# A change to a kernel

A Trainium2 kernel in Tile. Each change is traced through the code before it is run; then its result is given, and at the end why.

## The inputs

From the reference program:

~~~python
kernel_name = 'mk_seq_postln_d1_jaxref_r4_a7640d'
_drawn_inputs = setup_inputs
def setup_inputs(seed: int=0):
    np.random.seed(seed)
    _w = jnp.asarray
    def _L0_attn_setup():
        import jax, jax.numpy as jnp
        import numpy as np
        B, S, D, H = (2, 512, 512, 16)
        HD = D // H
        key = jax.random.key(seed)
        kx, kq, kk, kv, ko = jax.random.split(key, 5)
        scale = 1.0 / np.sqrt(D)
        return {'x': jax.random.normal(kx, (B, S, D), dtype=jnp.float32), 'wq': jax.random.normal(kq, (D, D), dtype=jnp.float32) * scale, 'wk': jax.random.normal(kk, (D, D), dtype=jnp.float32) * scale, 'wv': jax.random.normal(kv, (D, D), dtype=jnp.float32) * scale, 'wo': jax.random.normal(ko, (D, D), dtype=jnp.float32) * scale}
    _L0_attn_in = _L0_attn_setup()
    def _L0_ffn_setup():
        import jax, jax.numpy as jnp
        import numpy as np
        RANK = 64
        SCALING = 1.0 / RANK
        TEMPERATURE = 1.0
        key = jax.random.key(seed)
        k_x, k_a, k_b, k_w = jax.random.split(key, 4)
        B_, S, D = (4, 512, 512)
        E, R, O = (8, RANK, 512)
        x = jax.random.normal(k_x, (B_, S, D), dtype=jnp.float32)
        A = jax.random.normal(k_a, (E, R, D), dtype=jnp.float32) * (1.0 / np.sqrt(D))
        Bw = jax.random.normal(k_b, (E, O, R), dtype=jnp.float32) * 0.02
        Wr = jax.random.normal(k_w, (E, D), dtype=jnp.float32) * (1.0 / np.sqrt(D))
        br = jnp.zeros((E,), dtype=jnp.float32)
        return {'x': x, 'A': A, 'B': Bw, 'Wr': Wr, 'br': br}
    _L0_ffn_in = _L0_ffn_setup()
    _d = {'L0_attn_x': _L0_attn_in['x'], 'L0_attn_wq': _L0_attn_in['wq'], 'L0_attn_wk': _L0_attn_in['wk'], 'L0_attn_wv': _L0_attn_in['wv'], 'L0_attn_wo': _L0_attn_in['wo'], 'L0_ffn_A': _L0_ffn_in['A'], 'L0_ffn_B': _L0_ffn_in['B'], 'L0_ffn_Wr': _L0_ffn_in['Wr'], 'L0_ffn_br': _L0_ffn_in['br']}
    _x0 = _d['L0_attn_x']
    _d['L0_attn_x'] = jax.random.normal(jax.random.fold_in(jax.random.key(seed), 1), (4, 1024, 512), dtype=_x0.dtype)
    del _x0
    return _d
def setup_inputs(seed=0):
    import zlib
    import numpy as np
    out = dict(_drawn_inputs(seed))
    spreads = {'L0_ffn_br': (0.0, 0.8)}
    factors = {'L0_ffn_A': 8.0, 'L0_ffn_B': 8.0, 'L0_ffn_Wr': 8.0}
    for name, (base, spread) in spreads.items():
        noise = np.random.default_rng([zlib.crc32(name.encode()), seed]).standard_normal(out[name].shape)
        drawn = base * np.exp(spread * noise) if base else spread * noise
        out[name] = jnp.asarray(drawn.astype(out[name].dtype))
    for name, factor in factors.items():
        out[name] = (out[name] * factor).astype(out[name].dtype)
    return out
~~~

## The kernel

This version passes the check below.

~~~python
from contextlib import ExitStack
import concourse.bass as bass
import concourse.tile as tile
from concourse import mybir
from concourse.bass import ts
from concourse.masks import make_identity
from concourse._compat import with_exitstack
F32 = mybir.dt.float32
AF = mybir.ActivationFunctionType
ALU = mybir.AluOpType
AX = mybir.AxisListType
PSUM = bass.MemoryType.PSUM
P = 128
HD = 32
GH = P // HD
TB = 512
EPS = 1e-5
def spread(*lists):
    placed = [((i + 0.5) / len(w), n, f) for n, w in enumerate(lists) for i, f in enumerate(w)]
    return [f for _, _, f in sorted(placed, key=lambda x: x[:2])]
@with_exitstack
def attention_then_experts(
    ctx: ExitStack,
    tc: tile.TileContext,
    x: bass.AP,
    xt: bass.AP,
    wq: bass.AP,
    wk: bass.AP,
    wv: bass.AP,
    wo: bass.AP,
    wa: bass.AP,
    wb: bass.AP,
    wr: bass.AP,
    br: bass.AP,
    out: bass.AP,
    rank: int,
):
    nc = tc.nc
    B, S, D = x.shape
    E = wr.shape[1]
    C = D // P
    NK = S // P
    NB = S // TB
    NT = TB // P
    assert E * rank == D and P % rank == 0
    scaling = 1.0 / rank
    const = ctx.enter_context(tc.tile_pool(name="const", bufs=1))
    p1 = ctx.enter_context(tc.tile_pool(name="p1", bufs=1))
    p2 = ctx.enter_context(tc.tile_pool(name="p2", bufs=2))
    ps_s = ctx.enter_context(tc.tile_pool(name="ps_s", bufs=2, space=PSUM))
    ps_o = ctx.enter_context(tc.tile_pool(name="ps_o", bufs=1, space=PSUM))
    ps_m = ctx.enter_context(tc.tile_pool(name="ps_m", bufs=3, space=PSUM))
    def weight(name, src, eng):
        w = const.tile([P, C, src.shape[1]], F32, tag=name, name=name)
        eng.dma_start(w, src.rearrange("(c p) o -> p c o", p=P))
        return w
    def load_xt(b):
        t = p1.tile([P, C, S], F32, tag="xT", name=f"xT_{b}")
        src = xt[b].rearrange("(c p) s -> p c s", p=P)
        for n in range(NB):
            eng = (nc.sync, nc.scalar)[n % 2] if b == 0 else nc.sync
            eng.dma_start(t[:, :, ts(n, TB)], src[:, :, ts(n, TB)])
        return t
    wq_sb = weight("wq", wq, nc.sync)
    wk_sb = weight("wk", wk, nc.scalar)
    xT = {0: load_xt(0)}
    wv_sb = weight("wv", wv, nc.gpsimd)
    wo_sb = weight("wo", wo, nc.sync)
    wr_sb = weight("wr", wr, nc.gpsimd)
    wa_sb = weight("wa", wa, nc.sync)
    wb_sb = weight("wb", wb, nc.gpsimd)
    br_sb = const.tile([P, E], F32, tag="br", name="br_sb")
    nc.gpsimd.dma_start(br_sb, br.to_broadcast((P, E)))
    ident = const.tile([P, P], F32, tag="ident", name="ident")
    make_identity(nc, ident)
    eps = const.tile([P, 1], F32, tag="eps", name="eps")
    nc.gpsimd.memset(eps, EPS)
    rev = const.tile([P, NT, E], F32, tag="rev", name="rev")
    for e in range(E):
        nc.gpsimd.memset(rev[:, :, e], float(E - e))
    expand = const.tile([E, D], F32, tag="expand", name="expand")
    nc.gpsimd.memset(expand, 1.0)
    nc.gpsimd.affine_select(
        out=expand, in_=expand, compare_op=ALU.is_ge, fill=0.0, base=0, pattern=[[1, D]], channel_multiplier=-rank
    )
    nc.gpsimd.affine_select(
        out=expand, in_=expand, compare_op=ALU.is_ge, fill=0.0, base=rank - 1, pattern=[[-1, D]], channel_multiplier=rank
    )
    units = [(b, g) for b in range(B) for g in range(C)]
    qT, kT, vS, aT = {}, {}, {}, {}
    def project_qk(b, g):
        q_t = p2.tile([P, S], F32, tag="qT", name=f"qT_{b}_{g}")
        k_t = p2.tile([P, S], F32, tag="kT", name=f"kT_{b}_{g}")
        qT[b, g], kT[b, g] = q_t, k_t
        def block(dst, w, n, copy):
            def f():
                ps = ps_m.tile([P, TB], F32, tag="m", name="ps_qk")
                for c in range(C):
                    nc.tensor.matmul(
                        ps, w[:, c, ts(g, P)], xT[b][:, c, ts(n, TB)], start=(c == 0), stop=(c == C - 1)
                    )
                copy(dst[:, ts(n, TB)], ps)
            return f
        return [
            block(dst, w, n, copy)
            for n in range(NB)
            for dst, w, copy in ((q_t, wq_sb, nc.scalar.copy), (k_t, wk_sb, nc.vector.tensor_copy))
        ]
    def project_v(b):
        v_t = p2.tile([P, NK, D], F32, tag="v", name=f"v_{b}")
        vS[b] = v_t
        def row(t):
            def f():
                ps = ps_m.tile([P, TB], F32, tag="m", name="ps_v")
                for c in range(C):
                    nc.tensor.matmul(
                        ps[:, :D], xT[b][:, c, ts(t, P)], wv_sb[:, c, :], start=(c == 0), stop=(c == C - 1)
                    )
                nc.scalar.copy(v_t[:, t, :], ps[:, :D])
            return f
        return [row(t) for t in range(NK)]
    def before(u):
        if u == len(units):
            return []
        b, g = units[u]
        work = project_qk(b, g) + (project_v(b) if g == 0 else [])
        if g == C - 1 and b + 1 < B:
            work.insert(2 * NB, lambda: xT.update({b + 1: load_xt(b + 1)}))
        return work
    def attend(u):
        b, g = units[u]
        den = p2.tile([P, NK, GH], F32, tag="dn", name=f"den_{b}_{g}")
        acc, weights = {}, {}
        def softmax(t, heads):
            rows = [slice(j * HD, (j + 1) * HD) for j in heads]
            tiles = [ps_s.tile([P, NB, TB], F32, tag="s", name="ps_s") for _ in heads]
            for n in range(NB):
                for ps, r in zip(tiles, rows):
                    nc.tensor.matmul(ps[:, n, :], qT[b, g][r, ts(t, P)], kT[b, g][r, ts(n, TB)], start=True, stop=True)
            probs = []
            for ps, j in zip(tiles, heads):
                neg = p2.tile([P, 1], F32, tag="neg", name="neg", bufs=4)
                nc.vector.tensor_reduce(neg, ps, axis=AX.XY, op=ALU.max, negate=True)
                pr = p2.tile([P, NK, P], F32, tag="p", name="probs", bufs=3)
                nc.scalar.activation(
                    pr.rearrange("p k q -> p (k q)"),
                    ps.rearrange("p n q -> p (n q)"),
                    AF.Exp,
                    bias=neg,
                    accum_out=den[:, t, j : j + 1],
                )
                probs.append(pr)
            return probs
        def turn(t, heads, probs):
            for j, pr in zip(heads, probs):
                w = p2.tile([P, NK, P], F32, tag="w", name="weights", bufs=5)
                for i in range(2):
                    ps = ps_m.tile([P, NK // 2, P], F32, tag="m", name="ps_w")
                    for k in range(NK // 2):
                        nc.tensor.transpose(ps[:, k, :], pr[:, i * (NK // 2) + k, :], ident)
                    copy = nc.vector.tensor_copy if i else nc.scalar.copy
                    copy(w[:, ts(i, NK // 2), :], ps)
                weights[t, j] = w
        def combine(t):
            n = t // NT
            if t % NT == 0:
                acc[n] = ps_o.tile([P, NT, P], F32, tag="o", name="ps_acc")
            for k in range(NK):
                for j in range(GH):
                    nc.tensor.matmul(
                        acc[n][j * HD : (j + 1) * HD, t % NT, :],
                        vS[b][:, k, g * P + j * HD : g * P + (j + 1) * HD],
                        weights[t, j][:, k, :],
                        start=(k == 0),
                        stop=(k == NK - 1),
                    )
            if t % NT == NT - 1:
                divide(n)
        def divide(n):
            rec = p2.tile([P, NT, GH], F32, tag="rec", name="rec")
            nc.vector.reciprocal(rec, den[:, ts(n, NT), :])
            wide = p1.tile([P, NT, GH, HD], F32, tag="recT", name="wide")
            nc.gpsimd.tensor_copy(wide, rec.unsqueeze(3).to_broadcast((P, NT, GH, HD)))
            ps = ps_m.tile([P, NT, P], F32, tag="m", name="ps_rec")
            for i in range(NT):
                nc.tensor.transpose(ps[:, i, :], wide[:, i, :, :].rearrange("p h d -> p (h d)"), ident)
            recT = p1.tile([P, NT, P], F32, tag="recT", name="recT")
            nc.scalar.copy(recT, ps)
            if n == 0:
                aT[b, g] = p2.tile([P, S], F32, tag="aT", name=f"aT_{b}_{g}", bufs=5)
            nc.vector.tensor_mul(aT[b, g][:, ts(n, TB)].rearrange("p (t q) -> p t q", q=P), acc[n], recT)
        late = []
        def step(t, heads):
            def f():
                probs = softmax(t, heads)
                if late:
                    finish(*late.pop())
                late.append((t, heads, probs))
            return f
        def finish(t, heads, probs):
            turn(t, heads, probs)
            if heads[-1] == GH - 1:
                combine(t)
        pairs = [(j, j + 1) for j in range(0, GH, 2)]
        return [step(t, heads) for t in range(NK) for heads in pairs] + [lambda: finish(*late.pop())]
    def after(b, n):
        s = {}
        def load():
            s["h"] = p2.tile([P, NT, D], F32, tag="h", name=f"h_{b}_{n}")
            nc.sync.dma_start(s["h"], x[b, ts(n, TB), :].rearrange("(t p) d -> p t d", p=P))
        def stats(t):
            if t == 0:
                s["mv"] = p2.tile([P, NT, 2], F32, tag="mv", name="mv")
            st = p2.tile([P, 6], F32, tag="st", name="st")
            nc.vector.bn_stats(st, s["h"][:, t, :])
            nc.vector.bn_aggr(s["mv"][:, t, :], st)
        def norm():
            std = p2.tile([P, NT], F32, tag="std", name="std")
            nc.scalar.activation(std, s["mv"][:, :, 1], AF.Sqrt, bias=eps)
            rstd = p2.tile([P, NT], F32, tag="rstd", name="rstd")
            nc.vector.reciprocal(rstd, std)
            for t in range(NT):
                nc.vector.tensor_scalar(
                    s["h"][:, t, :], s["h"][:, t, :], s["mv"][:, t, 0:1], rstd[:, t : t + 1], ALU.subtract, ALU.mult
                )
        def project(t):
            def f():
                ps = ps_m.tile([P, TB], F32, tag="m", name="ps_wo")
                for c in range(C):
                    nc.tensor.matmul(
                        ps[:, :D],
                        aT[b, c][:, n * TB + t * P : n * TB + (t + 1) * P],
                        wo_sb[:, c, :],
                        start=(c == 0),
                        stop=(c == C - 1),
                    )
                nc.vector.tensor_add(s["h"][:, t, :], ps[:, :D], s["h"][:, t, :])
                stats(t)
            return f
        def turn(t):
            def f():
                if t == 0:
                    s["hT"] = p1.tile([P, C, TB], F32, tag="hT", name="hT")
                ps = ps_m.tile([P, C, P], F32, tag="m", name="ps_hT")
                for c in range(C):
                    nc.tensor.transpose(ps[:, c, :], s["h"][:, t, ts(c, P)], ident)
                nc.scalar.copy(s["hT"][:, :, ts(t, P)], ps)
            return f
        def route():
            ps = ps_m.tile([P, NT, E], F32, tag="m", name="ps_lg")
            for t in range(NT):
                for c in range(C):
                    nc.tensor.matmul(
                        ps[:, t, :], s["hT"][:, c, ts(t, P)], wr_sb[:, c, :], start=(c == 0), stop=(c == C - 1)
                    )
            every = (P, NT, E)
            lg = p2.tile([P, NT, E], F32, tag="lg", name="lg")
            nc.vector.tensor_add(lg, ps, br_sb.unsqueeze(1).to_broadcast(every))
            top = p2.tile([P, NT], F32, tag="top", name="top")
            nc.vector.tensor_reduce(top, lg, axis=AX.X, op=ALU.max)
            nc.vector.tensor_sub(lg, lg, top.unsqueeze(2).to_broadcast(every))
            ex = p2.tile([P, NT, E], F32, tag="ex", name="ex")
            nc.scalar.activation(ex, lg, AF.Exp)
            den = p2.tile([P, NT], F32, tag="den", name="den")
            nc.vector.tensor_reduce(den, ex, axis=AX.X, op=ALU.add)
            gate = p2.tile([P, NT], F32, tag="gate", name="gate")
            nc.vector.reciprocal(gate, den)
            nc.vector.tensor_scalar_mul(gate, gate, scaling)
            pick = p2.tile([P, NT, E], F32, tag="pick", name="pick")
            nc.vector.tensor_scalar(pick, lg, 0.0, None, ALU.is_equal)
            nc.vector.tensor_mul(pick, pick, rev)
            first = p2.tile([P, NT], F32, tag="first", name="first")
            nc.vector.tensor_reduce(first, pick, axis=AX.X, op=ALU.max)
            nc.vector.tensor_tensor(pick, pick, first.unsqueeze(2).to_broadcast(every), ALU.is_equal)
            nc.vector.tensor_mul(pick, pick, gate.unsqueeze(2).to_broadcast(every))
            pt = ps_m.tile([P, TB], F32, tag="m", name="ps_gate")
            for t in range(NT):
                nc.tensor.matmul(pt[:E, ts(t, P)], pick[:, t, :], ident, start=True, stop=True)
            s["gT"] = p2.tile([E, TB], F32, tag="gT", name="gT")
            nc.scalar.copy(s["gT"], pt[:E, :])
        def up(k):
            def f():
                if k == 0:
                    s["u"] = p1.tile([P, C, TB], F32, tag="u", name="u")
                pg = ps_m.tile([P, TB], F32, tag="m", name="ps_g")
                nc.tensor.matmul(pg, expand[:, ts(k, P)], s["gT"], start=True, stop=True)
                nc.scalar.copy(s["u"][:, k, :], pg)
                ps = ps_m.tile([P, TB], F32, tag="m", name="ps_up")
                for c in range(C):
                    nc.tensor.matmul(
                        ps, wa_sb[:, c, ts(k, P)], s["hT"][:, c, :], start=(c == 0), stop=(c == C - 1)
                    )
                nc.vector.tensor_mul(s["u"][:, k, :], ps, s["u"][:, k, :])
            return f
        def down(t):
            def f():
                ps = ps_m.tile([P, TB], F32, tag="m", name="ps_dn")
                for k in range(C):
                    nc.tensor.matmul(
                        ps[:, :D], s["u"][:, k, ts(t, P)], wb_sb[:, k, :], start=(k == 0), stop=(k == C - 1)
                    )
                nc.vector.tensor_add(s["h"][:, t, :], ps[:, :D], s["h"][:, t, :])
                stats(t)
            return f
        def store():
            norm()
            nc.sync.dma_start(out[b, ts(n, TB), :].rearrange("(t p) d -> p t d", p=P), s["h"])
        tiles = range(NT)
        return (
            [load] + [project(t) for t in tiles] + [norm],
            [turn(t) for t in tiles] + [route] + [up(k) for k in range(C)],
            [down(t) for t in tiles] + [store],
        )
    for f in before(0):
        f()
    for u, (b, g) in enumerate(units):
        rest = sum(after(b - 1, g), []) if b > 0 and g < NB else []
        for f in spread(attend(u), before(u + 1), rest):
            f()
    last = [after(B - 1, n) for n in range(NB)]
    ends = list(last[0][0])
    for n, (_, experts, rest) in enumerate(last):
        ends += spread(experts, last[n + 1][0] if n + 1 < NB else []) + rest
    for f in ends:
        f()
def kernel(
    L0_attn_x, L0_attn_wq, L0_attn_wk, L0_attn_wv, L0_attn_wo, L0_ffn_A, L0_ffn_B, L0_ffn_Wr, L0_ffn_br
):
    import numpy as np
    import concourse.bacc as bacc
    from concourse.bass_utils import run_bass_kernel_spmd
    x, A, Bw, br = (np.asarray(a) for a in (L0_attn_x, L0_ffn_A, L0_ffn_B, L0_ffn_br))
    E, R, D = A.shape
    layouts = {
        "x": x,
        "xt": x.transpose(0, 2, 1),
        "wq": np.asarray(L0_attn_wq).T,
        "wk": np.asarray(L0_attn_wk).T,
        "wv": np.asarray(L0_attn_wv).T,
        "wo": np.asarray(L0_attn_wo).T,
        "wa": A.reshape(E * R, D).T,
        "wb": Bw.transpose(0, 2, 1).reshape(E * R, -1),
        "wr": np.asarray(L0_ffn_Wr).T,
        "br": br.reshape(1, E),
    }
    nc = bacc.Bacc("TRN2", target_bir_lowering=False, num_devices=1)
    arrays, args = {}, []
    for name, a in layouts.items():
        a = np.ascontiguousarray(a)
        arrays[f"in_{name}"] = a
        args.append(nc.dram_tensor(f"in_{name}", a.shape, mybir.dt.from_np(a.dtype), kind="ExternalInput").ap())
    args.append(nc.dram_tensor("out_0", x.shape, F32, kind="ExternalOutput").ap())
    with tile.TileContext(nc) as tc:
        attention_then_experts(tc, *args, R)
    r = run_bass_kernel_spmd(nc, [arrays], core_ids=[0])
    return r.results[0]["out_0"]
~~~

## The check

Each version is built for the chip and then run in the instruction-level simulator with its race detector on. The run must end, and the outputs must be finite and agree with the reference within bounds. A version can fail by a data race, a semaphore race, a deadlock, NaN or inf, wrong values, a read of memory that it has not written, or a refusal by the build. The simulator fills memory that was never written with NaN and refuses most reads of bytes that still belong to an earlier tile. Tile gives a tile its slot at its first write; tiles of one tag take their slots in the order in which the code first writes them, while other ready work may be reordered; a deadlock over slots is found when the kernel is built. The race detector takes semaphore waits and drains, with what follows from them, as order. Queue order serves between TensorE's matmuls and transposes, except in the row-tile case below; on another engine it does not order a compute instruction's write after an earlier compute instruction's read, whatever the distance. It also counts as data races, when nothing orders them, two engines on one PSUM bank and 32-partition quadrant, reads included; two matmuls from different row tiles of one tiling mode into one bank and quadrant; and two Pool instructions in which different Q7 cores both read or both write the same 16 partitions, the cores being counted from each operand's start partition. A wait on an engine's compute instruction covers its earlier compute instructions. Most reads of SBUF or PSUM bytes last written under another tensor's name are refused, padding included.

## Change 1, to the kernel above

~~~diff
--- before.py
+++ after.py
@@ -6,6 +6,7 @@
 from concourse.masks import make_identity
 from concourse._compat import with_exitstack
 F32 = mybir.dt.float32
+BF16 = mybir.dt.bfloat16
 AF = mybir.ActivationFunctionType
 ALU = mybir.AluOpType
 AX = mybir.AxisListType
@@ -13,11 +14,17 @@
 P = 128
 HD = 32
 GH = P // HD
-TB = 512
+QC = 256
+NP = 3
 EPS = 1e-5
-def spread(*lists):
-    placed = [((i + 0.5) / len(w), n, f) for n, w in enumerate(lists) for i, f in enumerate(w)]
-    return [f for _, _, f in sorted(placed, key=lambda x: x[:2])]
+class InOrder:
+    def __init__(self, tc, engine):
+        self.tc, self.engine = tc, engine
+    def __getattr__(self, name):
+        build = getattr(self.engine, name)
+        def call(*args, **kwargs):
+            return self.tc.keep_in_program_order(build(*args, **kwargs))
+        return call
 @with_exitstack
 def attention_then_experts(
     ctx: ExitStack,
@@ -36,293 +43,425 @@
     rank: int,
 ):
     nc = tc.nc
+    pe, act, dve, pool, sync = (InOrder(tc, e) for e in (nc.tensor, nc.scalar, nc.vector, nc.gpsimd, nc.sync))
     B, S, D = x.shape
     E = wr.shape[1]
     C = D // P
     NK = S // P
-    NB = S // TB
-    NT = TB // P
-    assert E * rank == D and P % rank == 0
+    NQ = S // QC
+    TQ = QC // P
+    NS = 2 * NK
+    HT = NK // 2
+    assert E * rank == D and P % rank == 0 and NS == NQ * NK // 2
     scaling = 1.0 / rank
     const = ctx.enter_context(tc.tile_pool(name="const", bufs=1))
-    p1 = ctx.enter_context(tc.tile_pool(name="p1", bufs=1))
-    p2 = ctx.enter_context(tc.tile_pool(name="p2", bufs=2))
-    ps_s = ctx.enter_context(tc.tile_pool(name="ps_s", bufs=2, space=PSUM))
-    ps_o = ctx.enter_context(tc.tile_pool(name="ps_o", bufs=1, space=PSUM))
-    ps_m = ctx.enter_context(tc.tile_pool(name="ps_m", bufs=3, space=PSUM))
-    def weight(name, src, eng):
+    work = ctx.enter_context(tc.tile_pool(name="work", bufs=2))
+    psum = ctx.enter_context(tc.tile_pool(name="psum", bufs=1, space=PSUM))
+    banks = [psum.tile([P, 512], F32, tag=f"bank{i}", name=f"bank{i}") for i in range(8)]
+    turn_of = [0]
+    def bank():
+        turn_of[0] += 1
+        return banks[(turn_of[0] - 1) % len(banks)]
+    def weight(name, src):
         w = const.tile([P, C, src.shape[1]], F32, tag=name, name=name)
-        eng.dma_start(w, src.rearrange("(c p) o -> p c o", p=P))
-        return w
-    def load_xt(b):
-        t = p1.tile([P, C, S], F32, tag="xT", name=f"xT_{b}")
-        src = xt[b].rearrange("(c p) s -> p c s", p=P)
-        for n in range(NB):
-            eng = (nc.sync, nc.scalar)[n % 2] if b == 0 else nc.sync
-            eng.dma_start(t[:, :, ts(n, TB)], src[:, :, ts(n, TB)])
+        return w, lambda eng: eng.dma_start(w, src.rearrange("(c p) o -> p c o", p=P))
+    def load_xt(b, n):
+        t = work.tile([P, C, QC], F32, tag="xT", name="xT", bufs=3)
+        sync.dma_start(t, xt[b].rearrange("(c p) s -> p c s", p=P)[:, :, ts(n, QC)])
         return t
-    wq_sb = weight("wq", wq, nc.sync)
-    wk_sb = weight("wk", wk, nc.scalar)
-    xT = {0: load_xt(0)}
-    wv_sb = weight("wv", wv, nc.gpsimd)
-    wo_sb = weight("wo", wo, nc.sync)
-    wr_sb = weight("wr", wr, nc.gpsimd)
-    wa_sb = weight("wa", wa, nc.sync)
-    wb_sb = weight("wb", wb, nc.gpsimd)
+    wq_sb, load_wq = weight("wq", wq)
+    wk_sb, load_wk = weight("wk", wk)
+    wv_sb, load_wv = weight("wv", wv)
+    wo_sb, load_wo = weight("wo", wo)
+    wr_sb, load_wr = weight("wr", wr)
+    wa_sb, load_wa = weight("wa", wa)
+    wb_sb, load_wb = weight("wb", wb)
+    load_wq(sync)
+    load_wk(act)
+    ident = const.tile([P, P], F32, tag="ident", name="ident")
+    make_identity(nc, ident)
+    ident_b = const.tile([P, P], BF16, tag="ident_b", name="ident_b")
+    pool.tensor_copy(ident_b, ident)
+    ones_b = const.tile([P, P], BF16, tag="ones_b", name="ones_b")
+    pool.memset(ones_b, 1.0)
+    ones = const.tile([P, HD], F32, tag="ones", name="ones")
+    pool.memset(ones, 1.0)
+    power = const.tile([P, TQ], F32, tag="power", name="power")
+    pool.memset(power, -0.5)
+    rev = const.tile([P, TQ, E], F32, tag="rev", name="rev")
+    for e in range(E):
+        pool.memset(rev[:, :, e], float(E - e))
+    expand_f = work.tile([NP * E, D], F32, tag="both", name="expand_f")
+    pool.memset(expand_f, 0.0)
+    for i in range(NP):
+        pool.affine_select(
+            out=expand_f.rearrange("p (e r) -> p e r", r=rank),
+            in_=expand_f.rearrange("p (e r) -> p e r", r=rank),
+            compare_op=ALU.not_equal,
+            fill=1.0,
+            base=-i * E,
+            pattern=[[-1, E], [0, rank]],
+            channel_multiplier=1,
+        )
+    expand = const.tile([NP * E, D], BF16, tag="expand", name="expand")
+    pool.tensor_copy(expand, expand_f)
+    spread_m = [const.tile([P, HT, GH, HD], BF16, tag=f"sm{i}", name=f"sm{i}") for i in range(2)]
+    for t in spread_m:
+        pool.memset(t, 0.0)
+    load_wv(nc.gpsimd)
+    load_wo(nc.gpsimd)
+    load_wr(nc.gpsimd)
+    load_wa(nc.gpsimd)
+    load_wb(nc.gpsimd)
     br_sb = const.tile([P, E], F32, tag="br", name="br_sb")
     nc.gpsimd.dma_start(br_sb, br.to_broadcast((P, E)))
-    ident = const.tile([P, P], F32, tag="ident", name="ident")
-    make_identity(nc, ident)
-    eps = const.tile([P, 1], F32, tag="eps", name="eps")
-    nc.gpsimd.memset(eps, EPS)
-    rev = const.tile([P, NT, E], F32, tag="rev", name="rev")
-    for e in range(E):
-        nc.gpsimd.memset(rev[:, :, e], float(E - e))
-    expand = const.tile([E, D], F32, tag="expand", name="expand")
-    nc.gpsimd.memset(expand, 1.0)
-    nc.gpsimd.affine_select(
-        out=expand, in_=expand, compare_op=ALU.is_ge, fill=0.0, base=0, pattern=[[1, D]], channel_multiplier=-rank
-    )
-    nc.gpsimd.affine_select(
-        out=expand, in_=expand, compare_op=ALU.is_ge, fill=0.0, base=rank - 1, pattern=[[-1, D]], channel_multiplier=rank
-    )
+    def split(n, parts, name):
+        r = n
+        for i in range(1, NP):
+            rest = work.tile(list(n.shape), F32, tag=name, name=name, bufs=4)
+            dve.tensor_tensor(rest, r, parts[i - 1], ALU.subtract)
+            dve.tensor_copy(parts[i], rest)
+            r = rest
     units = [(b, g) for b in range(B) for g in range(C)]
-    qT, kT, vS, aT = {}, {}, {}, {}
-    def project_qk(b, g):
-        q_t = p2.tile([P, S], F32, tag="qT", name=f"qT_{b}_{g}")
-        k_t = p2.tile([P, S], F32, tag="kT", name=f"kT_{b}_{g}")
-        qT[b, g], kT[b, g] = q_t, k_t
-        def block(dst, w, n, copy):
-            def f():
-                ps = ps_m.tile([P, TB], F32, tag="m", name="ps_qk")
+    qk, vS, mT, aT, top, probs, dens = {}, {}, {}, {}, {}, {}, {}
+    def project_qk(u, n):
+        b, g = units[u]
+        s = {}
+        def load():
+            s["x"] = load_xt(b, n)
+        def run():
+            if n == 0:
+                qk[u] = work.tile([P, 2, S], F32, tag="qk", name="qk", bufs=3)
+            ps = bank()
+            for i, w in enumerate((wq_sb, wk_sb)):
                 for c in range(C):
-                    nc.tensor.matmul(
-                        ps, w[:, c, ts(g, P)], xT[b][:, c, ts(n, TB)], start=(c == 0), stop=(c == C - 1)
+                    pe.matmul(
+                        ps[:, ts(i, QC)], w[:, c, ts(g, P)], s["x"][:, c, :], start=(c == 0), stop=(c == C - 1)
                     )
-                copy(dst[:, ts(n, TB)], ps)
-            return f
-        return [
-            block(dst, w, n, copy)
-            for n in range(NB)
-            for dst, w, copy in ((q_t, wq_sb, nc.scalar.copy), (k_t, wk_sb, nc.vector.tensor_copy))
-        ]
-    def project_v(b):
-        v_t = p2.tile([P, NK, D], F32, tag="v", name=f"v_{b}")
-        vS[b] = v_t
+            act.copy(qk[u][:, :, ts(n, QC)], ps.rearrange("p (i q) -> p i q", q=QC))
+        return load, run
+    def project_v(b, n):
+        s = {}
+        def load():
+            s["x"] = load_xt(b, n)
         def row(t):
             def f():
-                ps = ps_m.tile([P, TB], F32, tag="m", name="ps_v")
+                if n == 0 and t == 0:
+                    vS[b] = [work.tile([P, NK, D // 2], F32, tag="v", name="v", bufs=3) for _ in range(2)]
+                ps = bank()
                 for c in range(C):
-                    nc.tensor.matmul(
-                        ps[:, :D], xT[b][:, c, ts(t, P)], wv_sb[:, c, :], start=(c == 0), stop=(c == C - 1)
-                    )
-                nc.scalar.copy(v_t[:, t, :], ps[:, :D])
+                    pe.matmul(ps, s["x"][:, c, ts(t, P)], wv_sb[:, c, :], start=(c == 0), stop=(c == C - 1))
+                for i in range(2):
+                    act.copy(vS[b][i][:, n * TQ + t, :], ps[:, ts(i, D // 2)])
             return f
-        return [row(t) for t in range(NK)]
-    def before(u):
-        if u == len(units):
-            return []
+        return [(load if t == 0 else None, row(t)) for t in range(TQ)]
+    def scores(u, s):
+        t, n = divmod(s, 2)
+        if s == 0:
+            top[u] = work.tile([P, NK, GH, 2], F32, tag="top", name="top")
+        tiles = [bank() for _ in range(GH)]
+        for j, ps in enumerate(tiles):
+            r = slice(j * HD, (j + 1) * HD)
+            pe.matmul(ps, qk[u][r, 0, ts(t, P)], qk[u][r, 1, ts(n, 512)], start=True, stop=True)
+        for j, ps in enumerate(tiles):
+            dve.tensor_reduce(top[u][:, t, j, n : n + 1], ps, axis=AX.X, op=ALU.max, negate=True)
+        if s % (NS // 2) == NS // 2 - 1:
+            h = s // (NS // 2)
+            a, c = (top[u][:, ts(h, HT), :, i] for i in range(2))
+            m = work.tile([P, HT, GH], F32, tag="m", name="m")
+            parts = [spread_m[h][:, :, :, i] for i in range(NP)]
+            dve.tensor_tensor(m, a, c, ALU.min)
+            dve.tensor_tensor(parts[0], a, c, ALU.min)
+            split(m, parts, "mrest")
+    def turn_m(u, h):
+        ps = bank()
+        for t in range(HT):
+            pe.matmul(
+                ps[:, ts(t, P)], spread_m[h][:, t, :, :].rearrange("p j i -> p (j i)"), ident_b, start=True, stop=True
+            )
+        mT[u, h] = work.tile([P, HT * P], BF16, tag="mT", name="mT", bufs=3)
+        act.copy(mT[u, h], ps)
+    def weigh(u, s):
+        c, kp = divmod(s, NK // 2)
+        h, off = divmod(c * QC, HT * P)
+        tiles = [bank() for _ in range(GH)]
+        rows = [slice(j * HD, (j + 1) * HD) for j in range(GH)]
+        for j, ps in enumerate(tiles):
+            r = slice(j * HD, j * HD + NP)
+            pe.matmul(
+                ps.rearrange("p (k q) -> p k q", q=QC),
+                ones_b[r, :],
+                mT[u, h][r, off : off + QC].unsqueeze(1).to_broadcast((NP, 2, QC)),
+                start=True,
+                stop=False,
+            )
+        for k in range(2):
+            for r, ps in zip(rows, tiles):
+                pe.matmul(
+                    ps[:, ts(k, QC)],
+                    qk[u][r, 1, ts(2 * kp + k, P)],
+                    qk[u][r, 0, ts(c, QC)],
+                    start=False,
+                    stop=(k == 1),
+                )
+        pr = work.tile([P, 2, GH, QC], F32, tag="probs", name="probs", bufs=5)
+        probs[u, c, kp] = pr
+        for j, ps in enumerate(tiles):
+            act.activation(pr[:, :, j, :], ps.rearrange("p (k q) -> p k q", q=QC), AF.Exp)
+        if kp == 0:
+            dens[u, c] = work.tile([P, GH * QC], F32, tag="dens", name="dens")
+            pool.tensor_add(
+                dens[u, c],
+                pr[:, 0].rearrange("p j q -> p (j q)"),
+                pr[:, 1].rearrange("p j q -> p (j q)"),
+            )
+        else:
+            for k in range(2):
+                pool.tensor_add(dens[u, c], dens[u, c], pr[:, k].rearrange("p j q -> p (j q)"))
+    def combine(u, c):
         b, g = units[u]
-        work = project_qk(b, g) + (project_v(b) if g == 0 else [])
-        if g == C - 1 and b + 1 < B:
-            work.insert(2 * NB, lambda: xT.update({b + 1: load_xt(b + 1)}))
-        return work
-    def attend(u):
-        b, g = units[u]
-        den = p2.tile([P, NK, GH], F32, tag="dn", name=f"den_{b}_{g}")
-        acc, weights = {}, {}
-        def softmax(t, heads):
-            rows = [slice(j * HD, (j + 1) * HD) for j in heads]
-            tiles = [ps_s.tile([P, NB, TB], F32, tag="s", name="ps_s") for _ in heads]
-            for n in range(NB):
-                for ps, r in zip(tiles, rows):
-                    nc.tensor.matmul(ps[:, n, :], qT[b, g][r, ts(t, P)], kT[b, g][r, ts(n, TB)], start=True, stop=True)
-            probs = []
-            for ps, j in zip(tiles, heads):
-                neg = p2.tile([P, 1], F32, tag="neg", name="neg", bufs=4)
-                nc.vector.tensor_reduce(neg, ps, axis=AX.XY, op=ALU.max, negate=True)
-                pr = p2.tile([P, NK, P], F32, tag="p", name="probs", bufs=3)
-                nc.scalar.activation(
-                    pr.rearrange("p k q -> p (k q)"),
-                    ps.rearrange("p n q -> p (n q)"),
-                    AF.Exp,
-                    bias=neg,
-                    accum_out=den[:, t, j : j + 1],
+        ps = bank()
+        v = vS[b][g // 2]
+        for k in range(NK):
+            for j in range(GH):
+                col = (g % 2) * P + j * HD
+                pe.matmul(
+                    ps[j * HD : (j + 1) * HD, 0:QC],
+                    v[:, k, col : col + HD],
+                    probs[u, c, k // 2][:, k % 2, j, :],
+                    start=(k == 0),
+                    stop=(k == NK - 1),
                 )
-                probs.append(pr)
-            return probs
-        def turn(t, heads, probs):
-            for j, pr in zip(heads, probs):
-                w = p2.tile([P, NK, P], F32, tag="w", name="weights", bufs=5)
-                for i in range(2):
-                    ps = ps_m.tile([P, NK // 2, P], F32, tag="m", name="ps_w")
-                    for k in range(NK // 2):
-                        nc.tensor.transpose(ps[:, k, :], pr[:, i * (NK // 2) + k, :], ident)
-                    copy = nc.vector.tensor_copy if i else nc.scalar.copy
-                    copy(w[:, ts(i, NK // 2), :], ps)
-                weights[t, j] = w
-        def combine(t):
-            n = t // NT
-            if t % NT == 0:
-                acc[n] = ps_o.tile([P, NT, P], F32, tag="o", name="ps_acc")
-            for k in range(NK):
-                for j in range(GH):
-                    nc.tensor.matmul(
-                        acc[n][j * HD : (j + 1) * HD, t % NT, :],
-                        vS[b][:, k, g * P + j * HD : g * P + (j + 1) * HD],
-                        weights[t, j][:, k, :],
-                        start=(k == 0),
-                        stop=(k == NK - 1),
-                    )
-            if t % NT == NT - 1:
-                divide(n)
-        def divide(n):
-            rec = p2.tile([P, NT, GH], F32, tag="rec", name="rec")
-            nc.vector.reciprocal(rec, den[:, ts(n, NT), :])
-            wide = p1.tile([P, NT, GH, HD], F32, tag="recT", name="wide")
-            nc.gpsimd.tensor_copy(wide, rec.unsqueeze(3).to_broadcast((P, NT, GH, HD)))
-            ps = ps_m.tile([P, NT, P], F32, tag="m", name="ps_rec")
-            for i in range(NT):
-                nc.tensor.transpose(ps[:, i, :], wide[:, i, :, :].rearrange("p h d -> p (h d)"), ident)
-            recT = p1.tile([P, NT, P], F32, tag="recT", name="recT")
-            nc.scalar.copy(recT, ps)
-            if n == 0:
-                aT[b, g] = p2.tile([P, S], F32, tag="aT", name=f"aT_{b}_{g}", bufs=5)
-            nc.vector.tensor_mul(aT[b, g][:, ts(n, TB)].rearrange("p (t q) -> p t q", q=P), acc[n], recT)
-        late = []
-        def step(t, heads):
-            def f():
-                probs = softmax(t, heads)
-                if late:
-                    finish(*late.pop())
-                late.append((t, heads, probs))
-            return f
-        def finish(t, heads, probs):
-            turn(t, heads, probs)
-            if heads[-1] == GH - 1:
-                combine(t)
-        pairs = [(j, j + 1) for j in range(0, GH, 2)]
-        return [step(t, heads) for t in range(NK) for heads in pairs] + [lambda: finish(*late.pop())]
+        for j in range(GH):
+            pe.matmul(
+                ps[j * HD : (j + 1) * HD, QC : 2 * QC], ones, dens[u, c][:, ts(j, QC)], start=True, stop=True
+            )
+        both = work.tile([P, 2 * QC], F32, tag="both", name="both")
+        act.copy(both, ps)
+        dve.reciprocal(both[:, QC:], both[:, QC:])
+        aT[b, g, c] = work.tile([P, QC], F32, tag="aT", name="aT", bufs=17)
+        dve.tensor_mul(aT[b, g, c], both[:, :QC], both[:, QC:])
     def after(b, n):
-        s = {}
+        s = {"h": {}, "ps": {}}
+        every = (P, TQ, E)
         def load():
-            s["h"] = p2.tile([P, NT, D], F32, tag="h", name=f"h_{b}_{n}")
-            nc.sync.dma_start(s["h"], x[b, ts(n, TB), :].rearrange("(t p) d -> p t d", p=P))
+            for t in range(TQ):
+                s["h"][t] = work.tile([P, D], F32, tag="h", name="h", bufs=6)
+                sync.dma_start(s["h"][t], x[b, ts(n * TQ + t, P), :])
         def stats(t):
             if t == 0:
-                s["mv"] = p2.tile([P, NT, 2], F32, tag="mv", name="mv")
-            st = p2.tile([P, 6], F32, tag="st", name="st")
-            nc.vector.bn_stats(st, s["h"][:, t, :])
-            nc.vector.bn_aggr(s["mv"][:, t, :], st)
+                s["mv"] = work.tile([P, TQ, 2], F32, tag="mv", name="mv")
+            st = work.tile([P, 6], F32, tag="st", name="st")
+            dve.bn_stats(st, s["h"][t])
+            dve.bn_aggr(s["mv"][:, t, :], st)
+            if t == TQ - 1:
+                var = work.tile([P, TQ], F32, tag="var", name="var")
+                pool.tensor_scalar_add(var, s["mv"][:, :, 1], EPS)
+                s["rstd"] = work.tile([P, TQ], F32, tag="rstd", name="rstd")
+                pool.tensor_tensor(s["rstd"], var, power, ALU.pow)
         def norm():
-            std = p2.tile([P, NT], F32, tag="std", name="std")
-            nc.scalar.activation(std, s["mv"][:, :, 1], AF.Sqrt, bias=eps)
-            rstd = p2.tile([P, NT], F32, tag="rstd", name="rstd")
-            nc.vector.reciprocal(rstd, std)
-            for t in range(NT):
-                nc.vector.tensor_scalar(
-                    s["h"][:, t, :], s["h"][:, t, :], s["mv"][:, t, 0:1], rstd[:, t : t + 1], ALU.subtract, ALU.mult
+            for t in range(TQ):
+                dve.tensor_scalar(
+                    s["h"][t], s["h"][t], s["mv"][:, t, 0:1], s["rstd"][:, t : t + 1], ALU.subtract, ALU.mult
                 )
         def project(t):
             def f():
-                ps = ps_m.tile([P, TB], F32, tag="m", name="ps_wo")
+                ps = bank()
                 for c in range(C):
-                    nc.tensor.matmul(
-                        ps[:, :D],
-                        aT[b, c][:, n * TB + t * P : n * TB + (t + 1) * P],
-                        wo_sb[:, c, :],
-                        start=(c == 0),
-                        stop=(c == C - 1),
-                    )
-                nc.vector.tensor_add(s["h"][:, t, :], ps[:, :D], s["h"][:, t, :])
+                    pe.matmul(ps, aT[b, c, n][:, ts(t, P)], wo_sb[:, c, :], start=(c == 0), stop=(c == C - 1))
+                dve.tensor_add(s["h"][t], ps, s["h"][t])
                 stats(t)
             return f
-        def turn(t):
-            def f():
-                if t == 0:
-                    s["hT"] = p1.tile([P, C, TB], F32, tag="hT", name="hT")
-                ps = ps_m.tile([P, C, P], F32, tag="m", name="ps_hT")
+        def turn():
+            s["hT"] = work.tile([P, C, QC], F32, tag="hT", name="hT", bufs=1)
+            for t in range(TQ):
+                ps = bank()
                 for c in range(C):
-                    nc.tensor.transpose(ps[:, c, :], s["h"][:, t, ts(c, P)], ident)
-                nc.scalar.copy(s["hT"][:, :, ts(t, P)], ps)
-            return f
-        def route():
-            ps = ps_m.tile([P, NT, E], F32, tag="m", name="ps_lg")
-            for t in range(NT):
+                    pe.transpose(ps[:, ts(c, P)], s["h"][t][:, ts(c, P)], ident)
+                act.copy(s["hT"][:, :, ts(t, P)], ps.rearrange("p (c q) -> p c q", q=P))
+        def logits():
+            ps = bank()[:, : TQ * E].rearrange("p (t e) -> p t e", e=E)
+            for t in range(TQ):
                 for c in range(C):
-                    nc.tensor.matmul(
+                    pe.matmul(
                         ps[:, t, :], s["hT"][:, c, ts(t, P)], wr_sb[:, c, :], start=(c == 0), stop=(c == C - 1)
                     )
-            every = (P, NT, E)
-            lg = p2.tile([P, NT, E], F32, tag="lg", name="lg")
-            nc.vector.tensor_add(lg, ps, br_sb.unsqueeze(1).to_broadcast(every))
-            top = p2.tile([P, NT], F32, tag="top", name="top")
-            nc.vector.tensor_reduce(top, lg, axis=AX.X, op=ALU.max)
-            nc.vector.tensor_sub(lg, lg, top.unsqueeze(2).to_broadcast(every))
-            ex = p2.tile([P, NT, E], F32, tag="ex", name="ex")
-            nc.scalar.activation(ex, lg, AF.Exp)
-            den = p2.tile([P, NT], F32, tag="den", name="den")
-            nc.vector.tensor_reduce(den, ex, axis=AX.X, op=ALU.add)
-            gate = p2.tile([P, NT], F32, tag="gate", name="gate")
-            nc.vector.reciprocal(gate, den)
-            nc.vector.tensor_scalar_mul(gate, gate, scaling)
-            pick = p2.tile([P, NT, E], F32, tag="pick", name="pick")
-            nc.vector.tensor_scalar(pick, lg, 0.0, None, ALU.is_equal)
-            nc.vector.tensor_mul(pick, pick, rev)
-            first = p2.tile([P, NT], F32, tag="first", name="first")
-            nc.vector.tensor_reduce(first, pick, axis=AX.X, op=ALU.max)
-            nc.vector.tensor_tensor(pick, pick, first.unsqueeze(2).to_broadcast(every), ALU.is_equal)
-            nc.vector.tensor_mul(pick, pick, gate.unsqueeze(2).to_broadcast(every))
-            pt = ps_m.tile([P, TB], F32, tag="m", name="ps_gate")
-            for t in range(NT):
-                nc.tensor.matmul(pt[:E, ts(t, P)], pick[:, t, :], ident, start=True, stop=True)
-            s["gT"] = p2.tile([E, TB], F32, tag="gT", name="gT")
-            nc.scalar.copy(s["gT"], pt[:E, :])
-        def up(k):
+            lg = s["lg"] = work.tile([P, TQ, E], F32, tag="lg", name="lg")
+            dve.tensor_add(lg, ps, br_sb.unsqueeze(1).to_broadcast(every))
+            best = work.tile([P, TQ], F32, tag="best", name="best")
+            dve.tensor_reduce(best, lg, axis=AX.X, op=ALU.max)
+            dve.tensor_sub(lg, lg, best.unsqueeze(2).to_broadcast(every))
+            s["ex"] = work.tile([P, TQ, E], F32, tag="ex", name="ex")
+            act.activation(s["ex"], lg, AF.Exp)
+        def gate():
+            lg = s["lg"]
+            den = work.tile([P, TQ], F32, tag="den", name="den")
+            dve.tensor_reduce(den, s["ex"], axis=AX.X, op=ALU.add)
+            gt = work.tile([P, TQ], F32, tag="gate", name="gate")
+            dve.reciprocal(gt, den)
+            dve.tensor_scalar_mul(gt, gt, scaling)
+            pick = work.tile([P, TQ, E], F32, tag="pick", name="pick")
+            dve.tensor_scalar(pick, lg, 0.0, None, ALU.is_equal)
+            dve.tensor_mul(pick, pick, rev)
+            first = work.tile([P, TQ], F32, tag="first", name="first")
+            dve.tensor_reduce(first, pick, axis=AX.X, op=ALU.max)
+            dve.tensor_tensor(pick, pick, first.unsqueeze(2).to_broadcast(every), ALU.is_equal)
+            dve.tensor_mul(pick, pick, gt.unsqueeze(2).to_broadcast(every))
+            s["g3"] = work.tile([P, TQ, NP, E], BF16, tag="g3", name="g3")
+            parts = [s["g3"][:, :, i, :] for i in range(NP)]
+            dve.tensor_copy(parts[0], pick)
+            split(pick, parts, "grest")
+        def turn_gate():
+            ps = bank()
+            for t in range(TQ):
+                pe.matmul(
+                    ps[: NP * E, ts(t, P)],
+                    s["g3"][:, t, :, :].rearrange("p i e -> p (i e)"),
+                    ident_b,
+                    start=True,
+                    stop=True,
+                )
+            s["gT"] = work.tile([NP * E, QC], BF16, tag="gT", name="gT")
+            act.copy(s["gT"], ps[: NP * E, :QC])
+        def up(k2):
             def f():
-                if k == 0:
-                    s["u"] = p1.tile([P, C, TB], F32, tag="u", name="u")
-                pg = ps_m.tile([P, TB], F32, tag="m", name="ps_g")
-                nc.tensor.matmul(pg, expand[:, ts(k, P)], s["gT"], start=True, stop=True)
-                nc.scalar.copy(s["u"][:, k, :], pg)
-                ps = ps_m.tile([P, TB], F32, tag="m", name="ps_up")
-                for c in range(C):
-                    nc.tensor.matmul(
-                        ps, wa_sb[:, c, ts(k, P)], s["hT"][:, c, :], start=(c == 0), stop=(c == C - 1)
-                    )
-                nc.vector.tensor_mul(s["u"][:, k, :], ps, s["u"][:, k, :])
+                if k2 == 0:
+                    s["u"] = work.tile([P, C, QC], F32, tag="u", name="u", bufs=1)
+                u = s["u"][:, ts(k2, 2), :]
+                pg, ps = bank(), bank()
+                for i in range(2):
+                    pe.matmul(pg[:, ts(i, QC)], expand[:, ts(2 * k2 + i, P)], s["gT"], start=True, stop=True)
+                act.copy(u, pg.rearrange("p (i q) -> p i q", q=QC))
+                for i in range(2):
+                    for c in range(C):
+                        pe.matmul(
+                            ps[:, ts(i, QC)],
+                            wa_sb[:, c, ts(2 * k2 + i, P)],
+                            s["hT"][:, c, :],
+                            start=(c == 0),
+                            stop=(c == C - 1),
+                        )
+                dve.tensor_mul(u, ps.rearrange("p (i q) -> p i q", q=QC), u)
             return f
         def down(t):
             def f():
-                ps = ps_m.tile([P, TB], F32, tag="m", name="ps_dn")
+                ps = bank()
                 for k in range(C):
-                    nc.tensor.matmul(
-                        ps[:, :D], s["u"][:, k, ts(t, P)], wb_sb[:, k, :], start=(k == 0), stop=(k == C - 1)
-                    )
-                nc.vector.tensor_add(s["h"][:, t, :], ps[:, :D], s["h"][:, t, :])
+                    pe.matmul(ps, s["u"][:, k, ts(t, P)], wb_sb[:, k, :], start=(k == 0), stop=(k == C - 1))
+                dve.tensor_add(s["h"][t], ps, s["h"][t])
                 stats(t)
             return f
         def store():
             norm()
-            nc.sync.dma_start(out[b, ts(n, TB), :].rearrange("(t p) d -> p t d", p=P), s["h"])
-        tiles = range(NT)
-        return (
-            [load] + [project(t) for t in tiles] + [norm],
-            [turn(t) for t in tiles] + [route] + [up(k) for k in range(C)],
-            [down(t) for t in tiles] + [store],
-        )
-    for f in before(0):
+            for t in range(TQ):
+                sync.dma_start(out[b, ts(n * TQ + t, P), :], s["h"][t])
+        first = [project(t) for t in range(TQ)]
+        light = [norm, turn, logits, gate, turn_gate]
+        second = [up(k) for k in range(C // 2)] + [down(t) for t in range(TQ)]
+        return load, first, light, second, store
+    steps = [(u, s) for u in range(-1, len(units)) for s in range(NS)]
+    fill = {at: [] for at in range(len(steps) + NS)}
+    small = {at: [] for at in range(len(steps) + 8 * NS)}
+    early = {at: [] for at in range(len(steps) + NS)}
+    def at(u, s):
+        return (u + 1) * NS + s
+    def put(where, load, run):
+        fill[where].append(run)
+        if load:
+            early[max(where - 2, 0)].append(load)
+    free = {u: [] for u in range(-1, len(units) + 1)}
+    for u in range(-1, len(units)):
+        slots = list(range(NS))
+        if u >= 0:
+            for c in range(NQ):
+                where = at(u, (c + 1) * (NS // NQ))
+                fill.setdefault(where, []).append(lambda u=u, c=c: combine(u, c))
+            slots = [s for s in slots if s % (NS // NQ)]
+        if u == -1:
+            others = [p for n in range(NQ) for p in project_v(0, n)]
+            others += [project_qk(1, n) for n in range(NQ)]
+            for i, (load, run) in enumerate(others):
+                put(at(-1, (i * NS) // len(others)), load, run)
+            continue
+        b, g = units[u]
+        for n in range(NQ):
+            if u + 2 < len(units):
+                put(at(u, 4 * n + 1), *project_qk(u + 2, n))
+        slots = [s for s in slots if s % 4 != 1]
+        if g >= C // 2 and b + 1 < B:
+            vs = [p for n in range(NQ) for p in project_v(b + 1, n)]
+            mine = vs[(g - C // 2) * NK // 2 : (g - C // 2 + 1) * NK // 2]
+            for i, p in enumerate(mine):
+                put(at(u, 4 * i + 2), *p)
+            slots = [s for s in slots if s % 4 != 2]
+        free[u] = slots
+    def pipeline(blocks):
+        order = list(blocks[0][1])
+        for i, blk in enumerate(blocks):
+            if i + 1 < len(blocks):
+                order += blocks[i + 1][1]
+            order += blk[3]
+        return order
+    def place(blocks, places, gap):
+        order = pipeline(blocks)
+        seat = {}
+        for where, run in zip(places, order):
+            fill.setdefault(where, []).append(run)
+            seat[id(run)] = where
+        for load, first, light, second, store in blocks:
+            early.setdefault(max(seat[id(first[0])] - 3, 0), []).append(load)
+            w = seat[id(first[-1])]
+            for i, f in enumerate(light):
+                small.setdefault(w + 1 + i * gap, []).append(f)
+            assert w + 1 + (len(light) - 1) * gap < seat[id(second[0])], "too near"
+            small.setdefault(seat[id(second[-1])] + 1, []).append(store)
+    for b in range(1, B):
+        places = [at(u, s) for u in range(b * C, (b + 1) * C) for s in free[u]]
+        place([after(b - 1, n) for n in range(NQ)], places, 1)
+    for n in range(NQ):
+        load, run = project_qk(0, n)
+        load()
+        run()
+    for i, (u, s) in enumerate(steps):
+        for f in early.get(i, []):
+            f()
+        if u >= 0:
+            weigh(u, s)
+        if u + 1 < len(units):
+            scores(u + 1, s)
+        for h in range(2):
+            if u + 1 < len(units) and (s + 0) == h * (NS // 2) + NS // 2 - 1:
+                small.setdefault(i + 1, []).insert(0, lambda u=u, h=h: turn_m(u + 1, h))
+        for f in small.get(i, []):
+            f()
+        for f in fill.get(i, []):
+            f()
+    for f in fill.get(len(steps), []):
         f()
-    for u, (b, g) in enumerate(units):
-        rest = sum(after(b - 1, g), []) if b > 0 and g < NB else []
-        for f in spread(attend(u), before(u + 1), rest):
-            f()
-    last = [after(B - 1, n) for n in range(NB)]
-    ends = list(last[0][0])
-    for n, (_, experts, rest) in enumerate(last):
-        ends += spread(experts, last[n + 1][0] if n + 1 < NB else []) + rest
-    for f in ends:
+    blocks = [after(B - 1, n) for n in range(NQ)]
+    order, loads = [], {0: [0, 1]}
+    for n, part in ((0, 1), (1, 1), (2, 1), (0, 3), (1, 3), (3, 1), (2, 3), (3, 3)):
+        if part == 1 and n + 1 < NQ and n > 0:
+            loads.setdefault(len(order), []).append(n + 1)
+        order += [(n, f) for f in blocks[n][part]]
+    waiting = {}
+    for i, (n, f) in enumerate(order):
+        for k in loads.get(i, []):
+            blocks[k][0]()
+        if f is blocks[n][3][0]:
+            for g in waiting.pop(n, []):
+                g()
         f()
+        for k in list(waiting):
+            waiting[k].pop(0)()
+            if not waiting[k]:
+                del waiting[k]
+        if f is blocks[n][1][-1]:
+            waiting[n] = list(blocks[n][2])
+        if f is blocks[n][3][-1]:
+            waiting[n] = [blocks[n][4]]
+    for g in sum(waiting.values(), []):
+        g()
 def kernel(
     L0_attn_x, L0_attn_wq, L0_attn_wk, L0_attn_wv, L0_attn_wo, L0_ffn_A, L0_ffn_B, L0_ffn_Wr, L0_ffn_br
 ):
~~~

### Trace

1. Hunks in order.
   - Header: adds BF16, QC=256, NP=3 and the `InOrder` wrapper around the five engines.
   - PSUM: three pools become eight persistent tiles `bank0..7`, handed out round-robin by `bank()`.
   - Constants: `ident_b`, `ones_b`, `ones`, `power`, `rev`, `expand` (24 rows), `sm0/sm1`.
   - Projections: tags `xT` (3), `qk` (3), `v` (3).
   - Attention: `scores` (negated maxima, 3-way bf16 split), `turn_m` (tag `mT`, 3), `weigh` (tag `probs`, 5, and `dens`, 2), `combine` (tags `both`, `aT` 17).
   - `after`: `h` (6), `hT` (bufs=1), `u` (bufs=1), `g3`, `gT`, rstd by pow on Pool.
   - Schedule: dictionaries `fill`, `small`, `early`, then `place`, the main loop and a tail.

2. SBUF space, per partition.
   - const: six weights 49152, wr 128, ident 512, ident_b 256, ones_b 256, ones 128, power 32, rev 64, expand 1024, sm 2048, br 32. Sum 53632.
   - work: xT 12288, both 4096, mrest 256, qk 24576, v 24576, top 512, m 128, mT 3072, probs 40960, dens 8192, aT 17408, h 12288, mv/st/var/rstd 256, hT 4096, router smalls 640, g3 192, grest 256, gT 1024, u 4096. Sum 158912.
   - Total 212544 against about 212800 (about 208 KiB). It fits by about 300 bytes.

3. Is the max subtraction right? `negate=True` gives −max per half, and `ALU.min` of the two halves gives −max overall. Three bf16 parts carry 24 bits. `sm` has columns j*32+i with the rest zeroed by `pool.memset(t, 0.0)`. `turn_m` multiplies by `ident_b`, giving partition 32j+i. `weigh` reads `r = slice(j * HD, j * HD + NP)`, which is those three rows. The arithmetic agrees.

4. Do row tiles clash in PSUM? In `weigh`, bank j gets the K=3 matmul at partition 32j and then K=32 at 32j: the same row tile. `scores` uses one bank per j. Between two uses of a bank stands a reader on ACT or DVE that the next write must wait for. In `combine` the four outputs lie in four quadrants, and the `ones` groups start only after the value groups have ended. The Trainium skill's PSUM page says `first_mm` clears bits and not data, so the finished sums survive.

5. Rotation of `qk`: qk[u+2] is first written at (u,1), while u and u+1 are live: three slots, and qk[u-1] had its last read at (u-1,15). `mT`: (u+1,1) is written at (u+1,0) and reuses (u,0), last read at (u,7). Both close.

6. `probs`: the fifth tile is written by weigh at s=4 before combine(c=0) in the `fill` of s=4. The sixth, at s=5, finds four being released. `dens` holds c and c+1 in two slots.

7. `v`: batch b+1 writes both halves at (g=2, s=2). One takes the third slot. The other needs v[b][0], whose last read is combine(g=1, c=3) at (g=2, s=0), earlier in code. It closes.

8. `xT`: in unit -1 the worst step is 12, with qk pieces 1, 2 and 3 live: three slots. Later, v and qk together hold two.

9. Seats of the expert blocks, b=1, first unit u=4 (g=0). `slots = [s for s in slots if s % (NS // NQ)]` with NS//NQ=4 drops 0,4,8,12. `s % 4 != 1` drops 1,5,9,13. Since g=0 is below C//2, nothing more is dropped. free[4] = 2,3,6,7,10,11,14,15.
   `pipeline` starts with blocks[0].first (2 entries), then blocks[1].first (2), then blocks[0].second (up0, up1, down0, down1). So project of block 0 sits at 2,3; project of block 1 at 6,7; up0 at 10, up1 at 11, down at 14,15.

10. `light = [norm, turn, logits, gate, turn_gate]`, placed at w+1+i with gap 1.
    - Block 0: w=3, so norm 4, turn 5, logits 6, gate 7, turn_gate 8. The assertion gives 8 < 10, true.
    - Block 1: w=7, so norm 8, turn 9, logits 10, gate 11, turn_gate 12. Its own up0 is at (5,6), so the assertion passes again.
    The assertion compares a block only with itself.

11. Question: does `hT` with one slot survive this? Block 0's `hT` is first written at step 5 and read by logits at 6 and by `up` at 10 and 11 (`s["hT"][:, c, :]`, rhs). Block 1's `turn` runs at step 9 and writes a new tile: `work.tile([P, C, QC], F32, tag="hT", name="hT", bufs=1)`. Its first write, `act.copy(s["hT"][:, :, ts(t, P)], ...)`, needs the only slot, which block 0 keeps until up1 at step 11 has read it.

12. Could that copy simply be scheduled later? `act` is `InOrder`, so every result passes through `keep_in_program_order`. Its body is not printed; by name it holds each engine's code order. The copy then stands before all ACT work of step 10, including the exponentials of `weigh` and up0's `act.copy(u, ...)`.
    On PE, step 10 issues `weigh` (4 banks) and `scores` (4 banks), all eight banks, before the fill that holds up0. One of them is the bank holding block 1's transpose, whose reader is the blocked copy. That matmul waits for ACT, and up0's matmuls stand behind it on PE.
    Cycle: copy of hT1 → slot → up0/up1 matmuls of block 0 → PE order → bank rewrite at step 10 → read by that same copy. The bank dependence is on the persistent tile, so it exists even if ACT alone were free to reorder.

13. Remaining places. `u` with one slot: block 0's last read is at (4,15) and block 1's first write at (5,6), in order. `aT`: 17 slots, one extra at (4,4), and projects at (4,2),(4,3) have released four before the next at (4,8). `h`: block 2's load at (4,15) gives six tiles, and block 3's at (5,11) follows block 0's store at (5,0). On Pool, whether `ALU.pow` is legal in a tensor-tensor is not something the Trainium skill says. Pool operands all start at partition 0.

14. Weighing. The space fits narrowly and the numerics and bank use hold. The `hT` conflict occurs on the first expert pair seated in batch 1's units and does not depend on timing. A slot wait that can never be met is found when the kernel is built, before any value is computed. The forecast is a deadlock over the single `hT` slot.

Verdict before the run: it deadlocks (chance of passing: 5 in 100).

### Result

The version deadlocked.

~~~text
DeadlockException: Deadlock detected!
Tile hT_3677 (needed by I-3682, InstTensorCopy from kernel.py::26) is waiting for a slot of tag 'hT' (without tag= or offset=, a tile's tag is its name) of pool 'work' (bufs=1); all of that tag's slots are held by hT_3429.
If the tiles on a line above must be live at the same time, raise bufs= for their tag or give some of them another tag.
  line 492, in kernel: with tile.TileContext(nc) as tc:
~~~

## Trying a fix

Steps 11 and 12 found this fault: hT_3677 is block 1's tile, first written by the `turn` copy, and hT_3429 is block 0's, which `up` still reads. With bufs=1 that wait never ends. A second slot needs 4096 bytes, but step 2 leaves only about 300, so tags with spare slots must supply them.

~~~diff
--- before.py
+++ after.py
@@ -92,5 +92,5 @@
     for e in range(E):
         pool.memset(rev[:, :, e], float(E - e))
-    expand_f = work.tile([NP * E, D], F32, tag="both", name="expand_f")
+    expand_f = work.tile([NP * E, D], F32, tag="both", name="expand_f", bufs=1)
     pool.memset(expand_f, 0.0)
     for i in range(NP):
@@ -180,5 +180,5 @@
                 ps[:, ts(t, P)], spread_m[h][:, t, :, :].rearrange("p j i -> p (j i)"), ident_b, start=True, stop=True
             )
-        mT[u, h] = work.tile([P, HT * P], BF16, tag="mT", name="mT", bufs=3)
+        mT[u, h] = work.tile([P, HT * P], BF16, tag="mT", name="mT", bufs=2)
         act.copy(mT[u, h], ps)
     def weigh(u, s):
@@ -237,8 +237,8 @@
                 ps[j * HD : (j + 1) * HD, QC : 2 * QC], ones, dens[u, c][:, ts(j, QC)], start=True, stop=True
             )
-        both = work.tile([P, 2 * QC], F32, tag="both", name="both")
+        both = work.tile([P, 2 * QC], F32, tag="both", name="both", bufs=1)
         act.copy(both, ps)
         dve.reciprocal(both[:, QC:], both[:, QC:])
-        aT[b, g, c] = work.tile([P, QC], F32, tag="aT", name="aT", bufs=17)
+        aT[b, g, c] = work.tile([P, QC], F32, tag="aT", name="aT", bufs=16)
         dve.tensor_mul(aT[b, g, c], both[:, :QC], both[:, QC:])
     def after(b, n):
@@ -274,5 +274,5 @@
             return f
         def turn():
-            s["hT"] = work.tile([P, C, QC], F32, tag="hT", name="hT", bufs=1)
+            s["hT"] = work.tile([P, C, QC], F32, tag="hT", name="hT", bufs=2)
             for t in range(TQ):
                 ps = bank()
@@ -440,8 +440,6 @@
         f()
     blocks = [after(B - 1, n) for n in range(NQ)]
-    order, loads = [], {0: [0, 1]}
+    order, loads = [], {0: [0, 1], 2: [2], 11: [3]}
     for n, part in ((0, 1), (1, 1), (2, 1), (0, 3), (1, 3), (3, 1), (2, 3), (3, 3)):
-        if part == 1 and n + 1 < NQ and n > 0:
-            loads.setdefault(len(order), []).append(n + 1)
         order += [(n, f) for f in blocks[n][part]]
     waiting = {}
~~~

At most two `hT` tiles are live in code order, tail included. Dropping one slot each of `both` (2048), `aT` (1024) and `mT` (1024) pays exactly the 4096 bytes, leaving 212544; their live counts are 1, 16 and 2. The tail hid a second wait: block 3's `h` load at index 4 would need eight slots of six before block 0's store. It moves to index 11, after that store. Untested values, races and `ALU.pow` on Pool remain the risk. Chance of passing: 72 in 100.

The patched version passed the check.

The run confirms that the program builds and passes with two `hT` slots, two `mT`, sixteen `aT` and one `both`; it was not run on a chip. The patch cures the deadlock and keeps the schedule, apart from the tail's load of block 3. With one `both` slot, a `combine` copy waits for the previous `dve.tensor_mul`, so that overlap is given up. No run tested the load at index 11 alone. The assertion in `place` still compares a block only with itself.

## Why change 1 failed

A tile keeps its slot until its last reader; that is Tile's slot rule, and the wait is fatal where that reader can itself run only after the waiting write, as here through the bank and the order kept on PE. Before the change, `sum(after(b - 1, g), [])` kept one block's `up` ahead of the next block's `turn`, and in the tail the next `experts` list began only after the previous one.

The same rule gives a second deadlock, by the code, in the tail: six `h` slots hold blocks 0 to 2 at order index 4, while block 0's store, which frees two, is issued later on the same in-order `sync`. The build stopped before showing it.

On a chip. The build stops while the instructions are being ordered, so no program exists and nothing reaches a chip.

The trace in hindsight. Steps 9 to 12 decided it: the seats, the single slot, then the bank cycle; the recount agrees. Step 12 rests on `keep_in_program_order`, whose body is not printed. Step 13 passed over the tail, where `hT` overlaps too: block 1's `turn` falls after order index 5, block 0's first `up` is index 6. Its account of `h` is right for the main loop but misses the tail, where block 3's load at index 4 precedes block 0's store. Steps 5 and 13 also show the spare room: by their reads and writes `mT` closes with two slots and `aT` with sixteen. The patched version keeps `ALU.pow` on Pool and the space total of step 2, so the check accepts both.

To carry over. When a change places the stages of several blocks by a table of steps, compare each block's first write of a tag with the last reads of the tiles that hold its slots, in the main loop and in the tail. An assertion about one block's own stages does not cover this. Where space is short, count the live tiles of every other tag: a spare slot there can pay for the missing one.
